# A change to a kernel

A Trainium2 kernel in raw Bass. Each change is traced through the code before it is run; then its result is given, and at the end why.

## The inputs

From the reference program:

~~~python
kernel_name = 'mk_rec_standalone_d1_rec_r8_42b6b2'
_drawn_inputs = setup_inputs
def setup_inputs(seed: int=0):
    np.random.seed(seed)
    _w = jnp.asarray
    def _rec_inputs():
        import jax
        import jax.numpy as jnp
        _rk = jax.random.key(seed)
        r_x = -0.000520686 + 1.00062 * jax.random.normal(jax.random.fold_in(_rk, 1), (2048, 32, 32), jnp.float32)
        return r_x
    r_x = _rec_inputs()
    def _L0_rec_setup():
        import jax, jax.numpy as jnp
        import numpy as np
        def _cin(x, Ws, bs):
            B, F, D = x.shape
            h = x
            directs = []
            n_layers = len(Ws)
            for i, (W, b) in enumerate(zip(Ws, bs)):
                O = W.shape[0]
                H = h.shape[1]
                z = jnp.einsum('bhd,bmd,ohm->bod', h, x, W.reshape(O, H, F))
                z = jax.nn.relu(z + b[None, :, None])
                if i < n_layers - 1:
                    half = O // 2
                    h, direct = (z[:, :half, :], z[:, half:, :])
                else:
                    direct = z
                directs.append(direct)
            out = jnp.concatenate(directs, axis=1)
            return jnp.sum(out, axis=-1)
        key = jax.random.key(seed)
        ks = jax.random.split(key, 4)
        B, F, D = (256, 32, 32)
        x = jax.random.normal(ks[0], (B, F, D), dtype=jnp.float32)
        W0 = jax.random.normal(ks[1], (128, 32 * F), dtype=jnp.float32) * 0.05
        W1 = jax.random.normal(ks[2], (128, 64 * F), dtype=jnp.float32) * 0.05
        W2 = jax.random.normal(ks[3], (1, 64 * F), dtype=jnp.float32) * 0.05
        return {'x': x, 'W0': W0, 'b0': jnp.zeros((128,), jnp.float32), 'W1': W1, 'b1': jnp.zeros((128,), jnp.float32), 'W2': W2, 'b2': jnp.zeros((1,), jnp.float32)}
    _L0_rec_all = _L0_rec_setup()
    _L0_rec_in = {k: v for k, v in _L0_rec_all.items() if k in ('W0', 'b0', 'W1', 'b1', 'W2', 'b2')}
    del _L0_rec_all
    return {'r_x': r_x, 'L0_rec_W0': _L0_rec_in['W0'], 'L0_rec_b0': _L0_rec_in['b0'], 'L0_rec_W1': _L0_rec_in['W1'], 'L0_rec_b1': _L0_rec_in['b1'], 'L0_rec_W2': _L0_rec_in['W2'], 'L0_rec_b2': _L0_rec_in['b2']}
def setup_inputs(seed=0):
    import zlib
    import numpy as np
    out = dict(_drawn_inputs(seed))
    spreads = {'L0_rec_b0': (0.0, 0.1), 'L0_rec_b1': (0.0, 0.1)}
    factors = {}
    for name, (base, spread) in spreads.items():
        noise = np.random.default_rng([zlib.crc32(name.encode()), seed]).standard_normal(out[name].shape)
        drawn = base * np.exp(spread * noise) if base else spread * noise
        out[name] = jnp.asarray(drawn.astype(out[name].dtype))
    for name, factor in factors.items():
        out[name] = (out[name] * factor).astype(out[name].dtype)
    return out
~~~

## The kernel

This version passes the check below.

~~~python
from contextlib import ExitStack
import concourse.bass as bass
from concourse import mybir
F32 = mybir.dt.float32
F32R = mybir.dt.float32r
ALU = mybir.AluOpType
RELU = mybir.ActivationFunctionType.Relu
COPY = mybir.ActivationFunctionType.Copy
AX_X = mybir.AxisListType.X
P = 128
Q = 32
BUFS = 4
def cin_kernel(nc, r_x, W0, b0, W1, b1, W2, b2, out):
    B, F, D = r_x.shape
    O = W0.shape[0]
    H = O // 2
    C = 512
    CB = C // D
    NC = B // CB
    NT = F // 4
    HI_LAG = 2
    XQ_LAG = 4
    G = 16
    T0 = 4
    CQ = C // 4
    UNITS = [(0, 0, 4, "pool"), (1, 0, 4, "pool"), (0, 4, 4, "dve"), (1, 4, 2, "pool"), (1, 6, 2, "pool")]
    NU = len(UNITS)
    NS = sum(how is not None for *_, how in UNITS)
    FIRST = [sum(u[2] for u in UNITS[:n]) for n in range(NU + 1)]
    NTS = FIRST[NS]
    MADE = [0, 2, 1, 3, 4]
    ORDER_ACT = ["layer 2", 0, 2, 1, "x", "16", "layer 1", 3, 4, "h"]
    ZPOS = 1
    VPOS = None
    UPOS = 0
    TAKEN = [0, 4, 2, 1, 3]
    def tiles(n):
        return slice(FIRST[n], FIRST[n + 1])
    def parts(n):
        return [slice(t, t + 2) for t in range(FIRST[n], FIRST[n + 1], 2)]
    assert F == Q and D == Q and O == P and NC % BUFS == 0 and NC > 2 * BUFS
    with ExitStack() as ctx:
        def sb(name, shape, dtype=F32):
            return ctx.enter_context(nc.sbuf_tensor(name, shape, dtype))
        def ps(name, shape):
            return ctx.enter_context(nc.psum_tensor(name, shape, F32))
        def sem(name):
            return ctx.enter_context(nc.semaphore(name))
        x4 = sb("x4", [P, C])
        xlo = sb("xlo", [P, BUFS, T0, C])
        xhi = sb("xhi", [P, 2, NT - T0, C])
        xq = sb("xq", [P, 2, CQ])
        prod0 = sb("prod0", [P, T0, C])
        xa = sb("xa", [P, C])
        xb = sb("xb", [P, C])
        prod16 = sb("prod16", [P, C])
        prod16r = sb("prod16r", [P, C], F32R)
        prod1 = sb("prod1", [P, 2 * NT, C])
        prodh = sb("prodh", [P, NTS, C], F32R)
        prodl = sb("prodl", [P, NTS, C], F32R)
        h2 = sb("h2", [P, C // 2])
        direct = sb("direct", [P, BUFS, C])
        v = sb("v", [P, CQ])
        zlast = sb("zlast", [P, B // 4])
        sums = sb("sums", [P, B])
        prod1flat = prod1[:, :, :].rearrange("p t n -> p (t n)")
        w0raw = prod1flat[:, 0:F * F]
        w1raw = prod0[:, :, :].rearrange("p t n -> p (t n)")
        wdbl = prod1flat[:, F * F:F * F + 3 * F * (2 * F + 1)].rearrange("p (n k) -> p n k", n=3)
        w16flat = prod1flat[:, 0:BUFS * (P + G)]
        w16 = w16flat.rearrange("p (k s) -> p k s", s=P + G)
        outT = prod1flat[:, 0:B // P * (O + 1)].rearrange("p (g k o) -> p g k o", k=4, o=O + 1)
        W = F * F + 3 * F * (2 * F + 1)
        w1rot = sums[:, 0:2 * F * F].rearrange("p (a r i) -> p a r i", a=2, i=F)
        w0rot = prod1flat[:, W:W + (F // 2 + 1) * F].rearrange("p (r i) -> p r i", i=F)
        w0T = sb("w0T", [P, T0, O])
        w16h = sb("w16h", [P, BUFS, O], F32R)
        w16l = sb("w16l", [P, BUFS, O], F32R)
        w1Th = sb("w1Th", [P, NTS, O], F32R)
        w1Tl = sb("w1Tl", [P, NTS, O], F32R)
        w2s = sb("w2s", [P, 2 * F])
        small = sb("biases_and_qsel", [P, 7])
        b0s, b1s, b2s = (small[:, n:n + 1] for n in range(3))
        ident = sb("ident", [P, P])
        qsel = small[:, 3:7]
        z0 = ps("z0", [P, C])
        z1 = [ps(f"z1_{i}", [P, C]) for i in range(2)]
        h1 = [[ps("ha_0", [P, C]), ps("ha_1", [P, C])], [ps("hb", [P, C])] * 2]
        xps = ps("xps", [P, C])
        uz = ps("uz", [P, C])
        u = uz[:, 0:CQ]
        zT = uz[:, CQ:CQ + 4]
        s_w0 = sem("w0_in")
        s_w1 = sem("w1_in")
        s_w = sem("small_weights_in")
        s_w1d = sem("w1_doubled")
        s_first = sem("chunk0_written")
        s_cst0 = sem("const_cleared")
        s_cst = sem("const_ready")
        s_prep = sem("weights_step")
        s_wrot = sem("weights_rotated")
        s_tr = sem("weights_transposed")
        s_trc = sem("weights_copied")
        s_wl = sem("weights_low")
        s_slab = sem("slab_written")
        s_x = [sem(f"x_ready{i}") for i in range(BUFS)]
        s_xq = [sem(f"xq_ready{i}") for i in range(2)]
        s_xhi = [sem(f"x_upper_ready{i}") for i in range(2)]
        s_xps = sem("x_in_psum")
        s_p0 = sem("prod0_ready")
        s_x16 = sem("x_pairs_ready")
        s_p16 = sem("prod16_ready")
        s_h16 = sem("prod16_high_ready")
        s_l16 = sem("prod16_low_ready")
        s_z0 = sem("z0_done")
        s_h = sem("h_ready")
        s_z0r = sem("z0_read")
        s_p1 = [sem(f"prod1_ready{n}") for n in range(NU)]
        s_hi = [sem(f"high_ready{n}") for n in range(NS)]
        s_lo = [sem(f"low_ready{n}") for n in range(NS)]
        s_used = [sem(f"prod1_used{n}") for n in range(NU)]
        s_h2 = sem("h2_ready")
        s_z1r = sem("z1_read")
        s_u = sem("u_done")
        s_v = sem("v_ready")
        s_zT = sem("zT_done")
        s_zl = sem("zlast_ready")
        s_sum = sem("sums_ready")
        s_ot = sem("out_transposed")
        s_otc = sem("out_copied")
        s_out = sem("out_written")
        xrows = nc.dram_tensor("x_rows", [2 * F, B * D], F32).ap()
        slab_in = r_x.rearrange("(s b) f d -> s f b d", b=BUFS * CB)
        def slab_rows(i):
            return xrows[:, bass.ds(i * BUFS * C, BUFS * C)].rearrange("f (b d) -> f b d", d=D)
        def windows(cols):
            (row, _), run = cols.ap
            return bass.AP(cols.tensor, cols.offset, [[row, F], [4 * row, T0], run])
        def rotated_x(k, t0, count):
            return xlo[:, k, t0:t0 + count, :] if t0 < T0 else xhi[:, k % 2, t0 - T0:t0 - T0 + count, :]
        outd = out.rearrange("(g p k) o -> p g k o", p=P, k=4)
        block = ctx.enter_context(nc.Block())
        def chunks(eng, first, step):
            for c in range(first, BUFS):
                step(c, c)
            with eng.Fori(1, NC // BUFS - 1) as i:
                for k in range(BUFS):
                    step(i * BUFS + k, k)
            for c in range(NC - BUFS, NC):
                step(c, c % BUFS)
        def known(c):
            return isinstance(c, int)
        def wait_from(eng, s, c, first, per, value):
            if not known(c) or c >= first:
                eng.wait_ge(s, value)
        def w1v(n):
            return w1raw[:, F * F * n:F * F * (n + 1)].rearrange("o (h m) -> o h m", m=F)
        def doubled(n):
            return wdbl[:, n, 0:2 * F * F].rearrange("o (h m) -> o h m", m=2 * F)
        def rotated(n, count):
            return wdbl[:, n, :].rearrange("o (h r) -> o r h", r=2 * F + 1)[:, 0:count, :]
        def low_half(eng, part):
            return eng.tensor_tensor(prodl[:, part, :], prod1[:, part, :], prodh[:, part, :].bitcast(F32),
                                     ALU.subtract)
        LOWS = [len(parts(n)) if UNITS[n][3] == "pool" else 1 for n in range(NS)]
        @block.sync
        def _(sp):
            def copy_slab(i):
                for half in range(2):
                    sp.dma_start(slab_rows(i)[F * half:F * half + F], slab_in[i]).then_inc(s_slab, 16)
            def copy_samples(a, b, done):
                for half in range(2):
                    sp.dma_start(slab_rows(0)[F * half:F * half + F, a:b], slab_in[0][:, a:b]).then_inc(done, 16)
            def load(c, k):
                if not known(c) or c >= BUFS:
                    sp.wait_ge(s_xps, c)
                if not known(c) or c >= HI_LAG:
                    load_hi(c - HI_LAG, (k - HI_LAG) % 2)
                if k == 0 and not (known(c) and c == 0):
                    load_pairs(c)
                for q in range(4):
                    sp.dma_start(xlo[Q * q:Q * q + Q, k, :, :],
                                 windows(xrows[q:q + F, bass.ds(c * C, C)])).then_inc(s_x[k], 16)
                if known(c) and 1 <= c < BUFS:
                    sp.wait_ge(s_xps, c)
                cols = xrows[0:F, bass.ds(c * C, C)]
                sp.dma_start(x4[:, :], cols.unsqueeze(0).broadcast_to([4, F, C])).then_inc(s_x[k], 16)
                if not known(c) or c >= XQ_LAG:
                    load_xq(c - XQ_LAG, (k - XQ_LAG) % 2)
            def load_hi(c, k):
                for q in range(4):
                    sp.dma_start(xhi[Q * q:Q * q + Q, k, :, :],
                                 windows(xrows[4 * T0 + q:4 * T0 + q + F, bass.ds(c * C, C)])).then_inc(s_xhi[k], 16)
            def load_pairs(c):
                for dst, row in ((xa, 0), (xb, G)):
                    src = xrows[row:row + G, bass.ds(c * C, BUFS * C)].rearrange("i (k n) -> k i n", n=C)
                    for half in range(2):
                        sp.dma_start(dst[P // 2 * half:P // 2 * half + P // 2, :], src).then_inc(s_x16, 16)
            def load_xq(c, k):
                cols = xrows[0:F, bass.ds(c * C, C)].rearrange("f (a j n) -> j a f n", a=2, j=2)
                for j in range(2):
                    sp.dma_start(xq[2 * Q * j:2 * Q * j + 2 * Q, k, :], cols[j]).then_inc(s_xq[k], 16)
            def slab(i, last=False):
                sp.wait_ge(s_slab, 32 * i + 32)
                if not last:
                    copy_slab(i + 1)
                for k in range(BUFS):
                    load(i * BUFS + k, k)
            copy_samples(0, CB, s_first)
            sp.wait_ge(s_first, 32)
            load(0, 0)
            copy_samples(CB, BUFS * CB, s_slab)
            sp.wait_ge(s_slab, 32)
            load_pairs(0)
            for k in range(1, BUFS):
                load(k, k)
            copy_slab(1)
            with sp.Fori(1, NC // BUFS - 1) as i:
                slab(i)
            slab(NC // BUFS - 1, last=True)
            sp.wait_ge(s_xps, NC)
            load_hi(NC - 2, 0)
            sp.wait_ge(s_p1[MADE[-1]], NC - 2)
            load_hi(NC - 1, 1)
            for c in range(NC - XQ_LAG, NC):
                sp.wait_ge(s_v, c - 1)
                load_xq(c, c % 2)
            sp.wait_ge(s_otc, 2)
            sp.dma_start(outd, outT[:, :, :, :]).then_inc(s_out, 16)
            sp.wait_ge(s_out, 16)
        XDMAS = 5
        @block.gpsimd
        def _(pool):
            nc.gpsimd.memset(w2s[:], 0.0).then_inc(s_cst, 1)
            nc.gpsimd.memset(ident[:], 0.0).then_inc(s_cst0, 1)
            nc.gpsimd.memset(qsel, 0.0).then_inc(s_cst0, 1)
            pool.wait_ge(s_cst0, 2)
            nc.gpsimd.affine_select(out=ident[:], in_=ident[:], compare_op=ALU.not_equal, fill=1.0, base=0,
                                    pattern=[[-1, P]], channel_multiplier=1).then_inc(s_cst, 1)
            for q in range(4):
                pool.wait_ge(s_cst, q + 2)
                nc.gpsimd.memset(qsel[Q * q:Q * q + Q, q:q + 1], 1.0).then_inc(s_cst, 1)
            def step(c, k):
                for n in MADE:
                    if UNITS[n][3] == "pool":
                        for j, part in enumerate(parts(n)):
                            pool.wait_ge(s_hi[n], LOWS[n] * c + j + 1)
                            low_half(nc.gpsimd, part).then_inc(s_lo[n], 1)
            chunks(pool, 0, step)
        ORDER = [(ab, t0 + j) for ab, t0, count, _ in UNITS for j in range(count)]
        GROUPS = 2 * NT // 4
        SPLIT_OF = [max(0, min(4, NTS - 4 * g)) for g in range(GROUPS)]
        def z1_tiles(g, a, b):
            return z1[g % 2][:, P * a:P * b].rearrange("p (t o) -> p t o", o=O)
        @block.tensor
        def _(pe):
            pe.wait_ge(s_cst, 6)
            pe.wait_ge(s_wrot, 1)
            for t in range(T0):
                mm = nc.tensor.transpose(z1[0][:, P * t:P * t + P],
                                         w0rot[:, 4 * t:4 * t + 4, :].rearrange("o r i -> o (r i)"), ident[:])
            mm.then_inc(s_tr, 1)
            for k in range(BUFS):
                mm = nc.tensor.transpose(z1[1][:, P * k:P * k + P], w16flat[:, P * k:P * k + P], ident[:])
            mm.then_inc(s_tr, 1)
            pe.wait_ge(s_wrot, 2)
            for g in range(GROUPS):
                pe.wait_ge(s_trc, g + 1)
                if g >= 1:
                    pe.wait_ge(s_wl, g)
                for j in range(4):
                    ab, t = ORDER[4 * g + j]
                    mm = nc.tensor.transpose(z1[g % 2][:, P * j:P * j + P],
                                             w1rot[:, ab, 4 * t:4 * t + 4, :].rearrange("o r i -> o (r i)"), ident[:])
                mm.then_inc(s_tr, 1)
            pe.wait_ge(s_trc, 2 + GROUPS)
            pe.wait_ge(s_wl, GROUPS + 1)
            def layer0(c, k):
                if not known(c) or c >= 1:
                    pe.wait_ge(s_z0r, c)
                pe.wait_ge(s_p0, c + 1)
                for t in range(T0):
                    nc.tensor.matmul(z0[:, :], w0T[:, t, :], prod0[:, t, :], start=(t == 0), stop=False)
                pe.wait_ge(s_l16, c // BUFS + 1 if known(c) else turn16[0])
                nc.tensor.matmul(z0[:, :], w16h[:, k, :], prod16r[:, :], start=False, stop=False)
                nc.tensor.matmul(z0[:, :], w16l[0:P // 2, k, :], prod16r[0:P // 2, :], start=False,
                                 stop=True).then_inc(s_z0, 1)
            def unit(z, n, first, last):
                for t in range(FIRST[n], FIRST[n + 1]):
                    if n < NS:
                        passes = ((w1Th[:, t, :], prodh[:, t, :]), (w1Th[:, t, :], prodl[:, t, :]),
                                  (w1Tl[:, t, :], prodh[:, t, :]))
                    else:
                        passes = ((w1T[:, t - NTS, :], prod1[:, t, :]),)
                    for m, (w, p) in enumerate(passes):
                        mm = nc.tensor.matmul(z, w, p, start=first and t == FIRST[n] and m == 0,
                                              stop=last and t == FIRST[n + 1] - 1 and m == len(passes) - 1)
                mm.then_inc(s_used[n], 1)
            def layer1(c, k):
                if not known(c) or c >= 2:
                    pe.wait_ge(s_z1r, c - 1)
                for m, n in enumerate(TAKEN):
                    pe.wait_ge(*((s_lo[n], LOWS[n] * (c + 1)) if n < NS else (s_p1[n], c + 1)))
                    unit(z1[k % 2][:, :], n, m == 0, m == NU - 1)
                    if m == ZPOS and (not known(c) or c + 2 < NC):
                        turn16[0] = c0[0] + 1 if k + 2 < BUFS else c0[0] + 2
                        layer0(c + 2, (k + 2) % BUFS)
                    if m == UPOS and (not known(c) or c >= 2):
                        layer2_u(c - 2, (k - 2) % BUFS)
            def layer2_u(c, k):
                pe.wait_ge(s_h2, c + 1)
                if not known(c) or c >= 1:
                    pe.wait_ge(s_zl, c)
                for j in range(2):
                    mm = nc.tensor.matmul(u[H * j:H * j + H, :], w2s[:, :], h2[:, CQ * j:CQ * j + CQ],
                                          start=True, stop=True)
                mm.then_inc(s_u, 1)
            def layer2_sum(c, k):
                pe.wait_ge(s_v, c + 1)
                nc.tensor.matmul(zT, v[:, :], qsel[:, :], start=True, stop=True).then_inc(s_zT, 1)
            def step(c, k):
                layer1(c, k)
                if not known(c) or c >= 2:
                    layer2_sum(c - 2, (k - 2) % BUFS)
            turn16 = [None]
            c0 = [0]
            layer0(0, 0)
            layer0(1, 1)
            for c in range(BUFS):
                step(c, c)
            with pe.Fori(1, NC // BUFS - 1) as i:
                c0[0] = i
                for k in range(BUFS):
                    step(i * BUFS + k, k)
            for c in range(NC - BUFS, NC):
                step(c, c % BUFS)
            for c in range(NC - 2, NC):
                layer2_u(c, c % BUFS)
                layer2_sum(c, c % BUFS)
            pe.wait_ge(s_sum, NC)
            sv = sums[:, :].rearrange("o (g p k) -> o g k p", p=P, k=4)
            banks = [z1[0], z1[1], h1[0][0], h1[0][1]]
            for g in range(B // (4 * P)):
                for k in range(4):
                    mm = nc.tensor.transpose(banks[g][:, P * k:P * k + P], sv[:, g, k, :], ident[:])
            mm.then_inc(s_ot, 1)
            pe.wait_ge(s_zl, NC)
            for g in range(B // (4 * P)):
                mm = nc.tensor.matmul(uz[:, 4 * g:4 * g + 4], zlast[:, P * g:P * g + P], qsel[:, :], start=True,
                                      stop=True)
            mm.then_inc(s_ot, 1)
        @block.scalar
        def _(act):
            def copy_x(c, k):
                act.wait_ge(s_x[k], turns[0] * 16 * XDMAS if turns[0] is not None else (c // BUFS + 1) * 16 * XDMAS)
                if not known(c) or c >= 1:
                    act.wait_ge(s_p0, c)
                nc.scalar.copy(xps[:, :], x4[:, :]).then_inc(s_xps, 1)
            turns = [None]
            act.dma_start(w0raw, W0).then_inc(s_w0, 16)
            act.dma_start(w1raw, W1).then_inc(s_w1, 16)
            act.dma_start(b0s[:, :], b0.rearrange("(o a) -> o a", a=1)).then_inc(s_w, 16)
            act.wait_ge(s_cst, 1)
            for half in range(2):
                act.dma_start(w2s[H * half:H * half + H, F * half:F * half + F],
                              W2.rearrange("a (h m) -> (a h) m", m=F)).then_inc(s_w, 16)
            act.dma_start(b1s[:, :], b1.rearrange("(o a) -> o a", a=1)).then_inc(s_w, 16)
            act.dma_start(b2s[:, :], b2.rearrange("(o a) -> o a", a=1).broadcast_to([P, 1])).then_inc(s_w, 16)
            act.wait_ge(s_w1, 16)
            for r in range(2):
                nc.scalar.copy(doubled(2)[:, :, F * r:F * r + F], w1v(1)).then_inc(s_w1d, 1)
            act.wait_ge(s_tr, 1)
            nc.scalar.copy(w0T[:, :, :].rearrange("p t o -> p (t o)"), z1[0][:, :]).then_inc(s_trc, 1)
            act.wait_ge(s_tr, 2)
            nc.scalar.copy(w16h[:, :, :], z1_tiles(1, 0, BUFS)).then_inc(s_trc, 1)
            copy_x(0, 0)
            for g in range(GROUPS):
                act.wait_ge(s_tr, g + 3)
                n = SPLIT_OF[g]
                if n:
                    cp = nc.scalar.copy(w1Th[:, 4 * g:4 * g + n, :], z1_tiles(g, 0, n))
                cp.then_inc(s_trc, 1)
            def round_unit(c, n):
                act.wait_ge(s_p1[n], c + 1)
                if not known(c) or c >= 1:
                    act.wait_ge(s_used[n], c)
                for part in parts(n):
                    nc.scalar.copy(prodh[:, part, :], prod1[:, part, :]).then_inc(s_hi[n], 1)
            def after0(c, k):
                act.wait_ge(s_z0, c + 1)
                for ab in range(2):
                    back = 2 - ab
                    if not known(c) or c >= back:
                        act.wait_ge(s_p1[last_made[ab]], c - back + 1)
                    if ab == 0:
                        for half in range(2):
                            last = nc.scalar.activation(h1[0][k % 2][H * half:H * half + H, :], z0[0:H, :], RELU,
                                                        bias=b0s[0:H, :])
                    else:
                        for q in range(4):
                            s = Q * ((q + 1) % 2)
                            last = nc.scalar.activation(h1[1][k % 2][Q * q:Q * q + Q, :], z0[s:s + Q, :], RELU,
                                                        bias=b0s[s:s + Q, :])
                    last.then_inc(s_h, 1)
                if not known(c) or c >= BUFS:
                    act.wait_ge(s_sum, c - BUFS + 1)
                nc.scalar.activation(direct[0:H, k, :], z0[H:O, :], RELU, bias=b0s[H:O, :]).then_inc(s_z0r, 1)
            def round16(g):
                act.wait_ge(s_p16, g + 1)
                if not known(g) or g >= 1:
                    act.wait_ge(s_z0, g * BUFS)
                nc.scalar.copy(prod16r[:, :], prod16[:, :]).then_inc(s_h16, 1)
            last_made = [[n for n in MADE if UNITS[n][0] == ab][-1] for ab in range(2)]
            def after1(c, k):
                act.wait_ge(s_used[TAKEN[-1]], c + 1)
                if not known(c) or c >= 1:
                    act.wait_ge(s_u, c)
                z = z1[k % 2]
                for half in range(2):
                    last = nc.scalar.activation(h2[H * half:H * half + H, :],
                                                z[0:H, C // 2 * half:C // 2 * (half + 1)], RELU, bias=b1s[0:H, :])
                last.then_inc(s_h2, 1)
                nc.scalar.activation(direct[H:O, k, :], z[H:O, :], RELU, bias=b1s[H:O, :]).then_inc(s_z1r, 1)
            def after2(c, k):
                act.wait_ge(s_zT, c + 1)
                nc.scalar.activation(zlast[:, bass.ds(4 * c, 4)].rearrange("p (a j) -> p j a", a=2),
                                     zT.rearrange("p (j a) -> p j a", a=2), RELU, bias=b2s[:, :]).then_inc(s_zl, 1)
            def step(c, k):
                for what in ORDER_ACT:
                    if what == "layer 1" and (not known(c) or c >= 1):
                        after1(c - 1, (k - 1) % BUFS)
                    elif what == "layer 2" and (not known(c) or c >= 3):
                        after2(c - 3, (k - 3) % BUFS)
                    elif what == "x" and (not known(c) or c + 2 < NC):
                        if not known(c):
                            turns[0] = c0[0] + 1 if k + 2 < BUFS else c0[0] + 2
                        copy_x(c + 2, (k + 2) % BUFS)
                    elif what == "16" and k == BUFS - 2 and not (known(c) and c + 2 >= NC):
                        round16(c0[0] + 1 if not known(c) else c // BUFS + 1)
                    elif what == "h" and (not known(c) or c + 1 < NC):
                        after0(c + 1, (k + 1) % BUFS)
                    elif isinstance(what, int):
                        round_unit(c, what)
            c0 = [None]
            act.wait_ge(s_w, 16 * 5)
            copy_x(1, 1)
            round16(0)
            after0(0, 0)
            for c in range(BUFS):
                step(c, c)
            with act.Fori(1, NC // BUFS - 1) as i:
                c0[0] = i
                for k in range(BUFS):
                    step(i * BUFS + k, k)
            turns[0] = None
            for c in range(NC - BUFS, NC):
                step(c, c % BUFS)
            after2(NC - 3, (NC - 3) % BUFS)
            after1(NC - 1, (NC - 1) % BUFS)
            after2(NC - 2, (NC - 2) % BUFS)
            after2(NC - 1, (NC - 1) % BUFS)
            act.wait_ge(s_ot, 2)
            nc.scalar.copy(outT[:, :, :, O:O + 1], uz[:, 0:B // P].rearrange("p (g k a) -> p g k a", k=4, a=1)
                           ).then_inc(s_otc, 1)
        @block.vector
        def _(dve):
            dve.wait_ge(s_w0, 16)
            w0v = w0raw.rearrange("o (h m) -> o h m", m=F)
            for r in range(2):
                nc.vector.tensor_tensor(doubled(0)[:, :, F * r:F * r + F], w0v, w0v.rearrange("o h m -> o m h"),
                                        ALU.add).then_inc(s_prep, 1)
            dve.wait_ge(s_prep, 2)
            nc.vector.tensor_copy(w0rot[:, :, :], rotated(0, F // 2 + 1)).then_inc(s_prep, 1)
            dve.wait_ge(s_prep, 3)
            nc.vector.tensor_scalar(w0rot[:, 0, :], w0rot[:, 0, :], 0.5, None, ALU.mult)
            nc.vector.memset(w16[:, :, :], 0.0).then_inc(s_prep, 1)
            dve.wait_ge(s_prep, 4)
            for half in range(2):
                last = nc.vector.tensor_copy(w16[:, :, P // 2 * half:P // 2 * half + G],
                                             w0rot[:, F // 2:F // 2 + 1, 0:G].broadcast_to([P, BUFS, G]))
            last.then_inc(s_wrot, 1)
            dve.wait_ge(s_w1, 16)
            for r in range(2):
                nc.vector.tensor_copy(doubled(1)[:, :, F * r:F * r + F], w1v(0)).then_inc(s_prep, 1)
            dve.wait_ge(s_prep, 6)
            dve.wait_ge(s_w1d, 2)
            for ab in range(2):
                for par in range(2):
                    last = nc.vector.tensor_copy(w1rot[:, ab, par::2, :], rotated(1 + (par + ab) % 2, F)[:, par::2, :])
            last.then_inc(s_wrot, 1)
            def layer0(c, k):
                dve.wait_ge(s_x[k], turns(c) * 16 * XDMAS)
                if not known(c) or c >= 1:
                    dve.wait_ge(s_z0, c)
                dve.wait_ge(s_xps, c + 1)
                nc.vector.tensor_tensor(prod0[:, :, :], xps[:, :].unsqueeze(1).broadcast_to([P, T0, C]),
                                        xlo[:, k, :, :], ALU.mult).then_inc(s_p0, 1)
            def layer1(c, k):
                for n in MADE:
                    ab, t0, count, how = UNITS[n]
                    dve.wait_ge(s_h, 2 * c + ab + 1)
                    if n == [m for m in MADE if UNITS[m][1] >= T0][0]:
                        dve.wait_ge(s_xhi[k % 2], 64 * (c // 2 + 1 if known(c) else 2 * base[0] + k // 2 + 1))
                    if VPOS == n and (not known(c) or c >= 2):
                        layer2(c - 2, (k - 2) % BUFS)
                        reduce(c - 2, (k - 2) % BUFS)
                    if not known(c) or c >= 1:
                        dve.wait_ge(s_lo[n], LOWS[n] * c)
                    nc.vector.tensor_tensor(prod1[:, tiles(n), :],
                                            h1[ab][k % 2][:, :].unsqueeze(1).broadcast_to([P, count, C]),
                                            rotated_x(k, t0, count), ALU.mult).then_inc(s_p1[n], 1)
                for n in range(NS):
                    if UNITS[n][3] == "dve":
                        dve.wait_ge(s_hi[n], len(parts(n)) * (c + 1))
                        low_half(nc.vector, tiles(n)).then_inc(s_lo[n], 1)
            def layer2(c, k):
                dve.wait_ge(s_u, c + 1)
                dve.wait_ge(s_xq[k % 2], 32 * (c // 2 + 1) if known(c) else 32 * (2 * (base[0] - (k >= BUFS - 2)) + k // 2 + 1))
                if not known(c) or c >= 1:
                    dve.wait_ge(s_zT, c)
                nc.vector.tensor_tensor(v[:, :], u, xq[:, k % 2, :], ALU.mult).then_inc(s_v, 1)
            def reduce(c, k):
                dve.wait_ge(s_z1r, c + 1)
                nc.vector.tensor_reduce(sums[:, bass.ds(c * CB, CB)],
                                        direct[:, k, :].rearrange("o (b d) -> o b d", d=D), AX_X,
                                        ALU.add).then_inc(s_sum, 1)
            index = [None]
            base = [None]
            def turns(c):
                return c // BUFS + 1 if known(c) else index[0]
            def step(c, k):
                more = k == BUFS - 2 and not (known(c) and c + 2 >= NC)
                g = c // BUFS + 1 if known(c) else base[0] + 1
                if not known(c) or c + 1 < NC:
                    layer0(c + 1, (k + 1) % BUFS)
                if more:
                    product16(g)
                layer1(c, k)
                if more:
                    low16(g)
                if VPOS is None and (not known(c) or c >= 2):
                    layer2(c - 2, (k - 2) % BUFS)
                    reduce(c - 2, (k - 2) % BUFS)
            def product16(g):
                dve.wait_ge(s_x16, 64 * (g + 1))
                nc.vector.tensor_tensor(prod16[:, :], xa[:, :], xb[:, :], ALU.mult).then_inc(s_p16, 1)
            def low16(g):
                dve.wait_ge(s_h16, g + 1)
                half = slice(P // 2, P)
                nc.vector.tensor_tensor(prod16r[half, :], prod16[half, :], prod16r[half, :].bitcast(F32),
                                        ALU.subtract).then_inc(s_l16, 1)
            dve.wait_ge(s_trc, 2)
            nc.vector.tensor_tensor(w16l[:, :, :], z1_tiles(1, 0, BUFS), w16h[:, :, :].bitcast(F32),
                                    ALU.subtract).then_inc(s_wl, 1)
            layer0(0, 0)
            product16(0)
            for g in range(GROUPS):
                dve.wait_ge(s_trc, g + 3)
                n = SPLIT_OF[g]
                nc.vector.tensor_tensor(w1Tl[:, 4 * g:4 * g + n, :], z1_tiles(g, 0, n),
                                        w1Th[:, 4 * g:4 * g + n, :].bitcast(F32), ALU.subtract).then_inc(s_wl, 1)
            low16(0)
            for c in range(BUFS):
                step(c, c)
            with dve.Fori(1, NC // BUFS - 1) as i:
                for k in range(BUFS):
                    base[0] = i
                    index[0] = i + 1 if k < BUFS - 1 else i + 2
                    step(i * BUFS + k, k)
            for c in range(NC - BUFS, NC):
                step(c, c % BUFS)
            for c in range(NC - 2, NC):
                layer2(c, c % BUFS)
                reduce(c, c % BUFS)
            dve.wait_ge(s_ot, 1)
            for g, bank in enumerate([z1[0], z1[1], h1[0][0], h1[0][1]]):
                last = nc.vector.tensor_copy(outT[:, g, :, 0:O], bank[:, :].rearrange("p (k o) -> p k o", k=4))
            last.then_inc(s_otc, 1)
_INS = ['r_x', 'L0_rec_W0', 'L0_rec_b0', 'L0_rec_W1', 'L0_rec_b1', 'L0_rec_W2', 'L0_rec_b2']
def kernel(**inputs):
    import numpy as _np
    import concourse.bacc as _bacc
    from concourse import mybir as _mybir
    from concourse.bass_utils import run_bass_kernel_spmd as _run
    nc = _bacc.Bacc("TRN2", target_bir_lowering=False, num_devices=1)
    arrays, args = {}, []
    for name in _INS:
        a = _np.ascontiguousarray(inputs[name])
        arrays[f"in_{name}_dram"] = a
        args.append(nc.dram_tensor(f"in_{name}_dram", a.shape, _mybir.dt.from_np(a.dtype), kind="ExternalInput").ap())
    shape = (inputs['r_x'].shape[0], inputs['L0_rec_W0'].shape[0] + 1)
    args.append(nc.dram_tensor("out_0_dram", shape, _mybir.dt.float32, kind="ExternalOutput").ap())
    cin_kernel(nc, *args)
    r = _run(nc, [arrays], core_ids=[0])
    return r.results[0]["out_0_dram"]
~~~

## The check

Each version is built for the chip and then run in the instruction-level simulator with its race detector on. The run must end, and the outputs must be finite and agree with the reference within bounds. A version can fail by a data race, a semaphore race, a deadlock, NaN or inf, wrong values, a read of memory that it has not written, or a refusal by the build. The simulator fills memory that was never written with NaN and refuses most reads of bytes that still belong to an earlier tile.

## Change 1, to the kernel above

~~~diff
--- before.py
+++ after.py
@@ -29,7 +29,7 @@
     FIRST = [sum(u[2] for u in UNITS[:n]) for n in range(NU + 1)]
     NTS = FIRST[NS]
     MADE = [0, 2, 1, 3, 4]
-    ORDER_ACT = ["layer 2", 0, 2, 1, "x", "16", "layer 1", 3, 4, "h"]
+    ORDER_ACT = [0, 2, 1, "x", "16", 3, "layer 2", "layer 1", 4, "h"]
     ZPOS = 1
     VPOS = None
     UPOS = 0
~~~

### Trace

1. One hunk. `ORDER_ACT` goes from `["layer 2", 0, 2, 1, "x", "16", "layer 1", 3, 4, "h"]` to `[0, 2, 1, "x", "16", 3, "layer 2", "layer 1", 4, "h"]`. In each Act step c, `after2(c-3)` (PSUM zT, zlast, s_zl) moves behind the rounds of units 0, 2, 1 and 3, `copy_x(c+2)` and `round16`. The round of unit 3 (prodh tiles 12:14, s_hi[3]) moves ahead of `after1(c-1)`. No shape, buffer or wait value changes.

2. Constants: FIRST = [0,4,8,12,14,16], NS = 5, NTS = 16, LOWS = [2,2,1,1,1], TAKEN = [0,4,2,1,3], UPOS = 0, ZPOS = 1. All ten entries remain, once each, so every increment total is unchanged.

3. Can the earlier round of unit 3 deadlock? `round_unit(c,3)` waits s_p1[3] >= c+1 and s_used[3] >= c. The second is the end of PE layer1(c-1). Inside it, `layer2_u(c-3)` needs s_h2 >= c-2 (after1(c-3), Act step c-2) and s_zl >= c-3 (after2(c-4), Act step c-1). `layer0(c+1)` needs s_p0 >= c+2, from Vector step c, which needs s_xps >= c+2 from Act step c-1. Its s_z0r >= c+1 is from after0(c), also step c-1. Nothing waits on after1(c-1) or after2(c-3). Closed on that side.

4. s_p1[3] >= c+1 is Vector layer1(c). It needs s_h from after0(c), pool lows of c-1, and xhi(c), loaded under `sp.wait_ge(s_xps, c)` in load(c+2), so s_xps >= c+2 from Act step c-1. Vector step c-1 must end first: layer2(c-3) needs u(c-3) from PE layer1(c-1), and reduce(c-3) needs s_z1r >= c-2 from Act step c-2. All are behind Act's position.

5. Does delayed after2 stall PE? u(c-2) sits in PE layer1(c) after unit 0 and needs s_zl >= c-2, which is after2(c-3) in Act step c. Before it Act needs PE layer1(c-1), Vector units 0, 2, 1, 3 of c and SP's x load for copy_x(c+2), plus round16 at k = 2. That wait, s_z0 >= 4g with c = 4g-2, is layer0(c+1) in PE layer1(c-1). after2 itself waits s_zT >= c-2, from layer2_sum(c-3) at the end of PE step c-1. Then `after1(c-1)` waits s_u >= c-1, which is u(c-2): "layer 2" still precedes "layer 1", so the cycle does not form.

6. Trips: at c = 0 neither layer entry runs. At c = 3, round 3 needs s_used[3] >= 3, then after2(0), which allows u(1), then after1(2) with s_u >= 2. At a loop trip c = 6: round 3, after2(3), u(4), after1(5) with s_u >= 5. At c = 63 "x" and "h" are skipped; after2(60) and after1(62) run, and the tail after2(61), after1(63), after2(62), after2(63) is untouched. SP's last `load_hi` waits on s_xps 64 (step 61) and s_p1[4] >= 62.

7. Did another buffer depend on after2 preceding copy_x? SP `load(c)` issues `load_xq(c-4)` after s_xps >= c, i.e. copy_x(c-1) in Act step c-3. It overwrites the xq slot read by Vector layer2(c-6). Formerly after2(c-6) stood before that copy and proved the read over. Now it stands after. Is another path left? `act.wait_ge(s_p0, c)` in copy_x(c-1) demands s_p0 >= c-1, from Vector layer0(c-2) in Vector step c-3. layer2(c-6) closes Vector step c-4, earlier in the same queue. The Trainium skill's VectorE and PSUM pages give strict FIFO and a next operation not starting until the pipe empties, so that increment implies the xq read finished. Example: load(10) overwrites slot 0 with chunk 6; layer2(4) precedes layer0(8), which releases copy_x(9). The same path orders the s_xq wait before the next s_xq increments.

8. The uz bank: u and zT share it. u(c) waits s_zl >= c, v(c) waits s_u, zT(c) waits s_v, after2(c) waits s_zT. This semaphore ring serialises all three engines whatever Act's order. xlo and xhi remain covered by s_p1 waits in earlier Act steps.

9. prodh tiles 12:14 are rewritten only after s_used[3] >= c; the preceding prodl subtraction was waited by PE through s_lo[3] before that use. direct slot (c-1)%4 is covered by s_sum in after0(c-1). No stale access appears.

10. No fault is found. The riskiest spot is the xq overwrite, now ordered through Act's waits on Vector, such as `act.wait_ge(s_p0, c)`, and Vector queue order. The forecast is a pass.

Verdict before the run: it passes the check (chance of passing: 88 in 100).

### Result

The version passed the check.

## Why change 1 passed

A near version deadlocked:

~~~text
DeadlockException: Deadlock detected!
simulate(): machine quiescent with 30 timeline(s) still parked — deadlock:
  core 0 I-1728: parked on SemWait { wait: SyncWait { sync_type: semaphore, id: 152, ant_name: Some("u_done"), wait_mode: sem_ge_imm, wait_value: Some(2), wait_reg: None }, receive_overhead_ns: 8 }
  core 0 I-2240: parked on SemWait { wait: SyncWait { sync_type: semaphore, id: 152, ant_name: Some("u_done"), wait_mode: sem_ge_imm, wait_value: Some(2), wait_reg: None }, receive_overhead_ns: 11 }
[cut]
~~~

From that version to this one:

~~~diff
--- before.py
+++ after.py
@@ -30,5 +30,5 @@
     NTS = FIRST[NS]
     MADE = [0, 2, 1, 3, 4]
-    ORDER_ACT = [0, 2, 1, "x", "16", 3, 4,"h", "layer 1", "layer 2"]
+    ORDER_ACT = [0, 2, 1, "x", "16", 3, "layer 2", "layer 1", 4, "h"]
     ZPOS = 1
     VPOS = None
~~~

The easiest break is the order of the two layer entries within one Act step. `after1(c-1)` runs `act.wait_ge(s_u, c)` with its own c, so it needs s_u >= c-1, which `layer2_u(c-2)` gives. That matmul first runs `pe.wait_ge(s_zl, c)`, so it needs s_zl >= c-2, given by `after2(c-3)` in the same Act step. "layer 2" must therefore precede "layer 1". This rule comes from the code, and the new `ORDER_ACT` keeps it. Moving round 3 ahead is safe: its s_used[3] >= c comes from the end of PE `layer1(c-1)`, which needs only earlier Act steps.

The near version ends in `"layer 1", "layer 2"`. At steps 1 and 2 no `s_zl` wait applies (`c >= 1` in `layer2_u`). At step 3, `after1(2)` waits for s_u >= 2, `layer2_u(1)` waits for s_zl >= 1, and `after2(0)` stands behind `after1(2)`. The message shows two waits parked on `u_done` at 2: likely Act's in `after1(2)` (I-1728 or I-2240) and Vector's in `layer2(1)`. The message does not name the engines. The other moves in that list ("h" and 4 ahead) are not needed for this cycle.

On a chip. No chip run of this version is shown, and a pass in the simulator leaves that open.

The trace in hindsight. The forecast was right. Step 5 decided it, naming the cycle that the near version closes.

Step 6 is false in its last trips: "At c = 63" and "s_xps 64 (step 61)" with "62". NC = 2048/16 = 128, so the last step is 127, with `after2(124)` and `after1(126)`; SP waits for s_xps 128, from `copy_x(127)` in step 125, and for s_p1[4] >= 126. The tail that it lists is also misnumbered: the code runs `after2(125)`, `after1(127)`, `after2(126)`, `after2(127)`. Its conclusion survives.

Step 7 overstates: "a next operation not starting until the pipe empties". The VectorE page adds that an operation that is not held starts earlier. The strict FIFO and `act.wait_ge(s_p0, c)` carry the xq argument; the run settles it for the simulator only.

To carry over. When entries of one engine's step are reordered, follow each wait through the other engines, and check that no wait needs an increment that the same engine now issues later in that step; start at the first trip on which both guards are true.
